# A change to a kernel

A Trainium2 kernel in Tile. Each change is traced through the code before it is run; then its result is given, and at the end why.

## The inputs

From the reference program:

~~~python
kernel_name = 'mk_gnn_preln_d2_gnn_r8_4a794c'
~~~

The reference program's inputs, by name, type and shape:

~~~text
x: float32 [12500, 256]
src: int32 [200000]
dst: int32 [200000]
edge_weight: float32 [200000]
L0_gnn_W_P_w: float32 [256, 128]
L0_gnn_W_P_b: float32 [128]
L0_gnn_W_pos: float32 [1, 128]
L0_gnn_q1: float32 [128, 128]
L0_gnn_k1: float32 [128, 128]
L0_gnn_v1: float32 [128, 128]
L0_gnn_ln1_s: float32 [128]
L0_gnn_ln1_b: float32 [128]
L0_gnn_q2: float32 [128, 128]
L0_gnn_k2: float32 [128, 128]
L0_gnn_v2: float32 [128, 128]
L0_gnn_ln2_s: float32 [128]
L0_gnn_ln2_b: float32 [128]
L0_gnn_inv_w: float32 [128, 256]
L0_gnn_inv_b: float32 [256]
L1_gnn_w_nbr: float32 [256, 256]
L1_gnn_w_own: float32 [256, 256]
L1_gnn_bias: float32 [256]
~~~

## The kernel

This version passes the check below. Parts that the changes do not touch are left out, as marked.

~~~python
import concourse.bass as bass
import concourse.tile as tile
from concourse import mybir
from concourse.masks import make_identity
from concourse._compat import with_exitstack
F32 = mybir.dt.float32
BF16 = mybir.dt.bfloat16
I32 = mybir.dt.int32
AF = mybir.ActivationFunctionType
OP = mybir.AluOpType
AX = mybir.AxisListType
EN = mybir.EngineType
PSUM = bass.MemoryType.PSUM
DRAM = bass.MemoryType.DRAM
P = 128
N = 12500
E = 200000
D = 128
GD = 256
HEAD = 8
HD = D // HEAD
AW = D + HEAD
NT = -(-N // P)
EC = -(-E // P)
ELAST = E - (P - 1) * EC
K = 4
LEAST = K - 1
RC = 16
NCOL = -(-max((NT - 1) * LEAST + -(-E // P), (E + NT * (P - 1)) // P) // RC) * RC
MAIN = 1616
SB, SEEN, STEP, FAR = 2, 3, 8, 1392
SEEN_ALL = NT * SEEN
NCOL_A = -(-(SEEN_ALL + FAR) // 16) * 16
MOST = STEP - 1
SLOPE, SLACK = 14.25, 4.0
CG = -(-NCOL // P)
RN = RC + RC // K
LG = 11
W = 1 << LG
# ... lines 40 to 47 left out
HI, LO, CB = -(-NT // 8), 8, 9
HPARTS = 7
HC = -(-EC // (CB * HPARTS)) * CB
# ... lines 51 to 54 left out
def gnn_kernel(ctx, tc, x, src, dst, edge_weight, wp_w, wp_b, w_pos, q1, k1, v1, ln1_s, ln1_b,
               q2, k2, v2, ln2_s, ln2_b, inv_w, inv_b, w_nbr, w_own, bias, out):
    nc = tc.nc
    const = ctx.enter_context(tc.tile_pool(name="const", bufs=1))
    dram = ctx.enter_context(tc.tile_pool(name="dram", bufs=1, space=DRAM))
    ident = const.tile([P, P], F32, name="ident")
    make_identity(nc, ident)
    iota_f = const.tile([P, P], F32, name="iota_f")
    with tc.tile_pool(name="first", bufs=1) as first:
        iota_i = first.tile([P, P], I32, name="iota_i")
# ... lines 65 to 70 left out
    ones = const.tile([P, P], F32, name="ones")
    nc.vector.memset(ones, 1.0)
    upto = const.tile([P, P], F32, name="upto")
    nc.gpsimd.affine_select(out=upto, in_=ones, compare_op=OP.is_ge, fill=0.0, base=0,
                            pattern=[[1, P]], channel_multiplier=-1)
    part_neg = const.tile([P, SB], F32, name="part_neg")
    for b in range(SB):
        nc.vector.tensor_scalar(part_neg[:, b:b + 1], part_f, -1.0, float(-b * P), op0=OP.mult, op1=OP.add)
# ... lines 79 to 82 left out
    none_row = const.tile([1, GD], BF16, name="none_row")
# ... lines 84 to 88 left out
    bits = const.tile([P, 8], I32, name="bits")
    for b in range(8):
        nc.vector.tensor_scalar(bits[:, b:b + 1], part_i, b, 1, op0=OP.logical_shift_right,
                                op1=OP.bitwise_and)
    turn = const.tile([P, 16], F32, name="turn")
    nc.vector.tensor_scalar(turn[:, 0:8], bits, -2.0, 1.0, op0=OP.mult, op1=OP.add)
    nc.vector.tensor_mul(turn[:, 8:15], turn[:, 0:7], turn[:, 1:8])
    def row(ap, n, name, pool=const):
        t = pool.tile([P, n], F32, name=name)
        nc.scalar.dma_start(t, bass.AP(tensor=ap.tensor, offset=ap.offset, ap=[[0, P], [1, n]]))
        return t
    def qkv_of(pool, layer):
        t = pool.tile([P, 3, D], F32, name=f"qkv{layer}")
        for j, w in enumerate(((q1, k1, v1), (q2, k2, v2))[layer]):
            nc.scalar.dma_start(t[:, j, :], w)
# ... lines 104 to 117 stand in the diff
    other_d = dram.tile([P, W], BF16, name="other")
    come_d = [dram.tile([E + P, 1], F32, name=f"come{i}") for i in range(3)]
    plan_d = [dram.tile([P, NCOL], F32, name=f"plan{i}") for i in range(3)]
    keep = ctx.enter_context(tc.tile_pool(name="keep", bufs=1))
    idx_a = keep.tile([P, NCOL_A], I32, name="idx_a")
    place_a = keep.tile([P, NCOL_A], F32, name="place_a")
    def rows_of(t):
        return min(P, N - t * P)
    def load_columns(dest, field, none):
        nc.vector.memset(dest, none)
        full = P - 1
        nc.sync.dma_start(dest[:full, 0:EC], field[0:full * EC].rearrange("(p c) -> p c", c=EC))
        nc.sync.dma_start(dest[full:P, 0:ELAST], field[full * EC:E][None, :])
    def count_tiles(pool, psum, key, shift, room, kinds=1):
        low = LO * kinds
        cross = psum.tile([P, CB * LO * 2], F32, name="small", tag="turned")
        nb = HC // CB
        planes = [r.bitcast(BF16)[:, 0:n * HC] for r, n in zip(room, (HI, low))]
        for part in range(HPARTS):
            have = min(HC, EC - part * HC)
# ... lines 138 to 140 left out
            nc.vector.tensor_scalar(ti[:, 0:have], key[:, part * HC:part * HC + have], shift, 128 * kinds - 1,
                                    op0=OP.logical_shift_right, op1=OP.bitwise_and)
            for n, down, mask, hot in ((HI, 3, 15, planes[0]), (low, 0, LO - 1, planes[1])):
                digit = pool.tile([P, HC], I32, name="digit")
                nc.vector.tensor_scalar(digit, ti, down, mask, op0=OP.logical_shift_right, op1=OP.bitwise_and)
                if n > LO and hot is planes[1]:
                    nc.vector.tensor_scalar(ti, ti, 4, LO, op0=OP.logical_shift_right, op1=OP.bitwise_and)
                    nc.vector.tensor_tensor(digit, digit, ti, op=OP.bitwise_or)
                short = pool.tile([P, HC], BF16, name="short")
                nc.vector.tensor_copy(short, digit)
                for i in range(n):
                    nc.vector.tensor_scalar(hot[:, i * HC:(i + 1) * HC], short, float(i), None, op0=OP.is_equal)
            for c in range(nb):
                nc.tensor.matmul(cross[:CB * HI, 0:CB * low], planes[0][:, c::nb], planes[1][:, c::nb],
                                 start=(part == 0 and c == 0), stop=(part == HPARTS - 1 and c == nb - 1))
            yield
        same = pool.tile([P, CB], F32, name="same")
        nc.vector.tensor_reduce(same, ident[:, 0:CB * HI].rearrange("p (h c) -> p c h", c=CB), AX.X, OP.add)
        own = pool.tile([P, LO * 2, CB], F32, name="own")
        nc.vector.tensor_mul(own[:CB * HI, 0:low], cross[:CB * HI, 0:CB * low].rearrange("p (l c) -> p l c", c=CB),
                             same[:CB * HI, None, :].to_broadcast([CB * HI, low, CB]))
        sums = pool.tile([P, LO * 2], F32, name="sums")
# ... lines 163 to 183 left out
    def columns_of(pool, psum, n, least):
# ... lines 185 to 187 left out
        cols = pool.tile([P, 1], F32, name="cols")
        nc.vector.tensor_scalar(cols, ni, float(least), None, op0=OP.max)
# ... lines 190 to 195 left out
        by = pool.tile([P, 1], F32, name="by")
        nc.vector.tensor_scalar(by, part_f, SLOPE, SLOPE + SLACK, op0=OP.mult, op1=OP.add)
        nc.vector.tensor_scalar(by, by, float(FAR), None, op0=OP.min)
# ... lines 199 to 204 left out
    def fillers(pool, dest, wide, parts):
        mask = wide.bitcast(I32)[:, 0:FILL]
        nc.vector.memset(dest, LAST)
        at = 0
        for n, want, bits_of in parts:
            for k in range(n):
                left = pool.tile([P, 1], F32, name="left")
# ... lines 212 to 219 left out
    def stage(pool, a, b, w, level, j):
# ... lines 221 to 233 left out
        mv, ov = (t.rearrange("p (g e) -> p g e", e=e) for t in (mask, old))
        nc.scalar.copy(ov, wv[:, :, 0, :])
        nc.vector.tensor_tensor(mv, lo, hi, op=OP.is_gt)
# ... lines 237 to 241 left out
    def turned(psum, a, b, final=None):
        for c in range(0, NB, K):
            pt = psum.tile([P, K, P], F32, name="turned", tag="turned")
# ... lines 245 to 252 left out
    def sort_edges(pool, psum, mine, other, weight=None, idx=None):
        short = weight is None and idx is None
# ... lines 255 to 279 left out
        if short:
            cols, ends = columns_of(pool, psum, n[:, 1:2], 1)
# ... lines 282 to 285 left out
        else:
            cols, _ = columns_of(pool, psum, n[:, 0:1], LEAST)
# ... lines 288 to 359 left out
    def plan_as_they_come(pool, psum):
# ... lines 361 to 372 left out
        room = [pool.tile([P, W], F32, name=f"room{i}") for i in range(2)]
        n = yield from count_tiles(pool, psum, key[:, 0:EC], 7, room)
        n = n[:, 0:1]
        cols, ends = columns_of(pool, psum, n, LEAST)
# ... lines 377 to 386 left out
        after = room[1][:, 0:CG * P]
# ... lines 388 to 395 left out
        tiles = pool.tile([P, CG], F32, name="tiles")
        nc.vector.tensor_copy(tiles, pc[:, :, 0])
        slot = pool.tile([P, CG], I32, name="slot")
        nc.gpsimd.iota(slot, pattern=[[P * P, CG]], base=0, channel_multiplier=P)
        at = pool.tile([P, CG], F32, name="at")
        nc.vector.tensor_tensor(at, slot, pc[:, :, 1], op=OP.add)
        begin = pool.tile([P, CG], I32, name="begin")
        nc.vector.tensor_scalar(begin, at, float(E), None, op0=OP.min)
        tiles_i = pool.tile([P, CG], I32, name="tiles_i")
        nc.vector.tensor_scalar(tiles_i, tiles, float(NT - 1), None, op0=OP.min)
        nc.vector.tensor_scalar(tiles, tiles, float(P), None, op0=OP.mult)
        yield
        near = near_d[1].rearrange("o (g a) r -> o g a r", g=CG)
        for a in range(P // RC):
            own = tiles_i[a * RC:(a + 1) * RC]
            nc.scalar.dma_start(near[0, :, a, 0:RC].rearrange("g r -> r g"), own)
            nc.scalar.dma_start(near[0, :, a, RC:].rearrange("g r -> r g"), own[::K])
        for g in range(CG):
            rows = pool.tile([P, 3, P], F32, name="rows", bufs=2)
# ... lines 415 to 423 left out
            pt = psum.tile([P, 3, P], F32, name="pt3", tag="turned")
# ... lines 425 to 435 left out
    def moments(node, y, n):
        st = node.tile([P, 6], F32, name="st")
        nc.vector.bn_stats(st[:n], y)
        mv = node.tile([P, 2], F32, name="mv", bufs=3)
        nc.vector.bn_aggr(mv[:n], st[:n])
        return mv
    def deviation(mv, n, eps):
        nc.scalar.activation(mv[:n, 1:2], mv[:n, 1:2], AF.Sqrt, bias=eps[:n])
    def mean_rstd(node, y, n, eps):
        mv = moments(node, y, n)
# ... lines 446 to 448 left out
    def relu_norm_t(node, psum, y, n):
        mv = mean_rstd(node, y, n, eps5)
        off = node.tile([P, 1], F32, name="off")
# ... lines 452 to 454 left out
        pt = psum.tile([P, 2, P], F32, name="pt", bufs=2)
# ... lines 456 to 460 left out
    def transposed(node, psum, e, n):
        pt = psum.tile([P, 2, P], F32, name="pt", bufs=2)
        nc.tensor.transpose(pt[:, 0, :n], e, ident[:n, :n])
        et = node.tile([P, P], F32, name="et")
        nc.scalar.copy(et[:, :n], pt[:, 0, :n])
        return et
    def project(node, psum, q, t, layer, e):
        n = rows_of(t)
        nc.sync.dma_start(emb_d[layer][t * P:t * P + n, :], e[:n])
        et = transposed(node, psum, e[:n], n)
# ... lines 471 to 476 left out
    def attended(node, acc, t, layer):
# ... lines 478 to 489 left out
        mv = mean_rstd(node, y[:n], n, eps6)
# ... lines 491 to 495 left out
    def embed(node, psum, wp_sb, zb, q, t):
        n = rows_of(t)
        xt = node.tile([P, GD], F32, name="xt", bufs=3)
        nc.sync.dma_start(xt[:n], x[t * P:t * P + n, :])
        ht = relu_norm_t(node, psum, xt[:n], n)
        pz = psum.tile([P, 2 * GD], F32, name="pz")
# ... lines 502 to 506 left out
    def between(node, psum, acc1, inv_sb, w2_sb, inv_b_sb, bias_sb, t):
        n = rows_of(t)
        xt = node.tile([P, GD], F32, name="xt", bufs=3)
# ... lines 510 to 513 left out
        et = transposed(node, psum, e[:n], n)
        po = psum.tile([P, 3 * D], F32, name="pq", bufs=2)
# ... lines 516 to 519 left out
        pz = psum.tile([P, 2 * GD], F32, name="pz")
# ... lines 521 to 526 left out
        for h, to in enumerate(acc1):
# ... lines 528 to 531 left out
    def chunk_tiles(near, engine):
        _, values = nc.values_load_multi_w_load_instructions(
            near, engines=[engine], min_val=0, max_val=NT - 1,
            skip_runtime_bounds_check_because="tiles are stored as NT - 1 at most")
        return values
    def add_window(acc, first, ps):
        to = acc[:, bass.ds(first, 2), :]
        nc.vector.tensor_add(to, to, ps)
    def add_window1(acc1, first, ps):
        for h, to in enumerate(acc1):
            add_window(to, first, ps[:, :, h * D:(h + 1) * D])
    def sum_up(ps, width, tiles, first, hot, rows):
        nc.tensor.matmul(ps[:, 1, :], none, none_row[:, 0:width], start=True, stop=False)
        for k in range(K):
            at = nc.s_assert_within(tiles[k] - first, 0, 1, skip_runtime_bounds_check_because=
# ... lines 547 to 553 left out
    def attention_edges(pool, psum, q, acc, idx, layer, chunks):
        for ch in chunks:
            spread = pool.tile([P, RC * P + 2 * RN], BF16, name="spread", bufs=2)
# ... lines 557 to 563 left out
            for g in range(0, RC, K2):
                kvg = pool.tile([P, K2, 2 * D], F32, name="kvg", bufs=3)
# ... lines 566 to 568 left out
                far = pool.tile([P, K2 * P], BF16, name="far", bufs=2)
                nc.scalar.activation(far, spread[:, g * P:(g + K2) * P], AF.Abs, bias=part_neg[:, 0:1])
                hot_t = pool.tile([P, K2, P], F32, name="hot_t", bufs=2)
                nc.scalar.activation(hot_t.rearrange("p k e -> p (k e)"), far, AF.Relu, bias=ones[:, 0:1], scale=-1.0)
                qe = psum.tile([P, K2, D], F32, name="qe", bufs=2)
                hot = pool.tile([P, K2, P], F32, name="hot", bufs=2)
                for k0 in range(0, K2, K):
                    ph = psum.tile([P, K, P], F32, name="ph")
                    for k in range(K):
                        nc.tensor.matmul(qe[:, k0 + k, :], hot_t[:, k0 + k, :],
                                         q[:, bass.ds(tiles[g + k0 + k], 1), :], start=True, stop=True)
                        nc.tensor.transpose(ph[:, k, :], hot_t[:, k0 + k, :], ident)
                    nc.scalar.copy(hot[:, k0:k0 + K, :], ph)
                kk, vv = kvg[:, :, 0:D], kvg[:, :, D:]
                nc.vector.tensor_mul(kk, qe, kk)
                att = pool.tile([P, K2 * HEAD], F32, name="att", bufs=2)
                nc.vector.tensor_reduce(att, kk.rearrange("p k (h d) -> p k h d", d=HD), AX.X, OP.add)
                nc.vector.tensor_scalar(att, att, 10.0, -10.0, op0=OP.min, op1=OP.max)
                ex = psum.tile([P, K2, HEAD], F32, name="ex")
                nc.scalar.activation(ex, att.rearrange("p (k h) -> p k h", h=HEAD), AF.Exp)
                nc.scalar.copy(kvg[:, :, D - HEAD:D], ex)
                nc.vector.tensor_mul(vv.rearrange("p k (h d) -> p k h d", d=HD),
                                     ex[:, :, :, None].to_broadcast([P, K2, HEAD, HD]),
                                     vv.rearrange("p k (h d) -> p k h d", d=HD))
                for k in range(0, K2, K):
                    w = (g + k) // K
                    ps = summed(psum, AW, tiles[g + k:g + k + K], tiles[RC + w], [hot[:, k + i, :] for i in range(K)],
                                [kvg[:, k + i, D - HEAD:] for i in range(K)])
                    add_window(acc, firsts[w], ps)
    def neighbour_edges(pool, psum, acc1, plan, chunks):
        for ch in chunks:
            near = pool.tile([1, RN], I32, name="near", bufs=2)
            nc.sync.dma_start(near, near_d[1][:, ch, :])
            tiles = chunk_tiles(near, EN.PE)
            firsts = chunk_tiles(near[:, RC:], EN.DVE)
            for g in range(0, RC, K):
                hg = pool.tile([P, K, GD], F32, name="hg", bufs=6)
                hot = pool.tile([P, K, P], F32, name="hot", bufs=3)
                for k in range(K):
                    c = ch * RC + g + k
                    gather(hg[:, k, :], th, plan[0].bitcast(I32)[:, c:c + 1])
                    nc.vector.tensor_scalar(hot[:, k, :], iota_f, plan[1][:, c:c + 1], plan[2][:, c:c + 1],
                                            op0=OP.is_equal, op1=OP.mult)
                ps = summed(psum, GD, tiles[g:g + K], tiles[RC + g // K], [hot[:, k, :] for k in range(K)],
                            [hg[:, k, :] for k in range(K)])
                add_window1(acc1, firsts[g // K], ps)
    def scheduled(slots, t, slot):
        for emit in slots.pop((t, slot), ()):
# ... lines 617 to 627 stand in the diff
            a = acc[:n, t, :]
# ... lines 629 to 664 stand in the diff
            pq = tiles["pq"] = slots["psum"].tile([P, 4 * P], F32, name="out_e", tag="n1")
            nc.tensor.matmul(pq[:n, 0:3 * D], tiles["et"][:, :n], qkv_sb[1].rearrange("p a b -> p (a b)"),
                             start=True, stop=True)
        def rows():
            nc.scalar.copy(q[:n, t, :], tiles["pq"][:n, 0:D])
            sb = tiles["kv"] = node.tile([P, 2 * D], F32, name="out_rows")
# ... lines 671 to 694 stand in the diff
            mv = tiles["mv"]
            nc.vector.reciprocal(mv[:n, 1:2], mv[:n, 1:2])
# ... lines 697 to 704 stand in the diff
                nc.tensor.transpose(pt[:, k, :n], tiles["c"][:n, k * P:(k + 1) * P], ident[:n, :n])
        def relu():
            ht = tiles["ht"] = node.tile([P, 2, P], F32, name="ht", bufs=1)
            nc.scalar.activation(ht[:, :, :n], tiles["pt2"][:, 0:2, :n], AF.Relu)
        def both():
            pz = tiles["pz"] = slots["psum"].tile([P, 4 * P], F32, name="out_c", tag="n2")
            for k in range(2):
                nc.tensor.matmul(pz[:n], tiles["ht"][:, k, :n], w2_sb[:, k].rearrange("p a b -> p (a b)"),
                                 start=(k == 0), stop=False)
            nc.tensor.matmul(pz[:n, GD:], ones_b[:, :n], rows3[:, 1, :], start=False, stop=True)
# ... lines 715 to 731 stand in the diff
        slots = {"at": {}, "psum": psum}
        iota_p, ex = still[:, 0:P], still[:, P:P + STEP * HEAD].rearrange("p (k h) -> p k h", h=HEAD)
        kvn = pool.tile([P, SB, 2 * D], F32, name="kvn")
# ... lines 735 to 742 stand in the diff
            def load():
                near = its["near"] = pool.tile([P, 2, SEEN * P], BF16, name="seen", bufs=2)
                for i, table in enumerate((place_d, other_d)):
                    nc.sync.dma_start(near[:, i, :], bass.AP(tensor=table.tensor, offset=table.offset + t * SEEN * P,
                                                             ap=[[0, P], [1, SEEN * P]]))
            def spread_hot():
                near = its["near"].rearrange("p a e -> p (a e)")
                far = pool.tile([P, (1 + SB) * SEEN * P], BF16, name="far")
                w = SEEN * P
                nc.scalar.activation(far[:, 0:2 * w], near, AF.Abs, bias=part_neg[:, 0:1])
                for b in range(1, SB):
                    nc.scalar.activation(far[:, (1 + b) * w:(2 + b) * w], near[:, w:], AF.Abs, bias=part_neg[:, b:b + 1])
                hot_t = its["hot_t"] = pool.tile([P, 1 + SB, SEEN, P], F32, name="hot_s")
                nc.scalar.activation(hot_t.rearrange("p a k e -> p (a k e)"), far, AF.Relu, bias=ones[:, 0:1], scale=-1.0)
            def take():
                hot_t = its["hot_t"]
                for key in "kqv":
                    to = its[key] = psum.tile([P, K, D], F32, name="qe", tag="qe", bufs=4)
                    for k in range(SEEN):
                        if key == "q":
                            nc.tensor.matmul(to[:, k, :], hot_t[:, 0, k, :], q[:, t, :], start=True, stop=True)
                            continue
                        half = slice(0, D) if key == "k" else slice(D, 2 * D)
# ... lines 766 to 790 stand in the diff
                for k in range(SEEN):
# ... lines 792 to 801 stand in the diff
            seen(t, before)
            after(slots, before, t)
        def load(i):
            spread = of["spread", i] = pool.tile([P, STEP * P + 2 * STEP], BF16, name="spread", bufs=3)
            c = SEEN_ALL + i * STEP
            nc.sync.dma_start(spread[:, 0:STEP * P],
                              bass.AP(tensor=place_d.tensor, offset=place_d.offset + c * P, ap=[[0, P], [1, STEP * P]]))
            nc.sync.dma_start(spread[0:1, STEP * P:].bitcast(I32), far_d[:, i * STEP:(i + 1) * STEP])
        def gathers(i):
            kvg = of["kvg", i] = wide.tile([P, STEP, 2 * D], F32, name="kvg", bufs=3)
# ... lines 812 to 822 stand in the diff
            of["qe", i] = []
            for k0 in range(0, STEP, K):
                qe = psum.tile([P, K, D], F32, name="qe", tag="qe", bufs=4)
                for k in range(K):
                    nc.tensor.matmul(qe[:, k, :], of["hot_t", i][:, k0 + k, :],
                                     q[:, bass.ds(of["tiles", i][k0 + k], 1), :], start=True, stop=True)
                of["qe", i].append(qe)
        def logits(i):
            kvg = of["kvg", i]
            for h, qe in enumerate(of.pop(("qe", i))):
                kk = kvg[:, h * K:(h + 1) * K, 0:D]
                nc.vector.tensor_mul(kk, qe, kk)
            att = of["att", i] = pool.tile([P, STEP * HEAD], F32, name="att", bufs=2)
            nc.vector.tensor_reduce(att, kvg[:, :, 0:D].rearrange("p k (h d) -> p k h d", d=HD), AX.X, OP.add)
            nc.vector.tensor_scalar(att, att, 10.0, -10.0, op0=OP.min, op1=OP.max)
        def exps(i):
            nc.scalar.activation(ex, of["att", i].rearrange("p (k h) -> p k h", h=HEAD), AF.Exp)
            nc.scalar.copy(of["kvg", i][:, :, D - HEAD:D], ex)
        def edge_hot(i):
            hot = of["hot", i] = wide.tile([P, STEP, P], F32, name="hot", bufs=2)
            c = SEEN_ALL + i * STEP
            nc.vector.tensor_tensor(hot, iota_p[:, None, :].to_broadcast([P, STEP, P]),
                                    place_a[:, c:c + STEP, None].to_broadcast([P, STEP, P]), op=OP.is_equal)
        def room_for(i):
            ps = of["ps", i] = psum.tile([P, 2, AW], F32, name="ps")
            nc.vector.memset(ps[:, 1, :], 0.0)
        def weighted(i):
            vv = of["kvg", i][:, :, D:].rearrange("p k (h d) -> p k h d", d=HD)
            nc.vector.tensor_mul(vv, ex[:, :, :, None].to_broadcast([P, STEP, HEAD, HD]), vv)
        def sums(i):
            ps = of["ps", i]
            tiles = of.pop(("tiles", i))
            for k, tile_of in enumerate(tiles):
                at = nc.s_assert_within(tile_of - tiles[0], 0, 1, skip_runtime_bounds_check_because=
                                        "a tile but the last has at least STEP - 1 columns, in the tiles' order")
                nc.tensor.matmul(ps[:, bass.ds(at, 1), :].rearrange("p a b -> p (a b)") if k else ps[:, 0, :],
                                 of["hot", i][:, k, :], of["kvg", i][:, k, D - HEAD:], start=(k == 0), stop=(k == STEP - 1))
        def adds(i):
            if i % 6 == 0:
                of["firsts"] = chunk_tiles(firsts[:, i:min(i + 6, steps)], EN.DVE)
            add_window(acc, of["firsts"][i % 6], of.pop(("ps", i)))
        def do(f, i, last=steps):
            if 0 <= i < last:
                f(i)
# ... lines 867 to 873 stand in the diff
                nc.sync.dma_start(place_a[:, 0:MAIN], plan_d[1][:, 0:MAIN])
            do(load, t + 4)
            if t == -4:
                for i in range(2):
# ... lines 878 to 905 stand in the diff
        steps = MAIN // K2
        of = {}
        def load(ch):
            near = of["near", ch] = pool.tile([1, RN], I32, name="near", bufs=2)
            nc.sync.dma_start(near, near_d[1][:, ch, :])
        def gathers(i):
            hg = of["hg", i] = wide.tile([P, K2, GD], F32, name="kvg", bufs=3)
            for k in range(K2):
                c = i * K2 + k
                gather(hg[:, k, :], th, plan[0][:, c:c + 1])
        def registers(i):
            near, g = of["near", i // 2], i % 2 * K2
            of["tiles", i] = chunk_tiles(near[:, g:g + K2], EN.PE)
            w = RC + i % 2 * (K2 // K)
            of["firsts", i] = chunk_tiles(near[:, w:w + K2 // K], EN.DVE)
        def edge_hot(i):
            hot = of["hot", i] = wide.tile([P, K2, P], F32, name="hot", bufs=2)
            for k in range(K2):
                c = i * K2 + k
                nc.vector.tensor_scalar(hot[:, k, :], iota_f, plan[1][:, c:c + 1], plan[2][:, c:c + 1],
                                        op0=OP.is_equal, op1=OP.mult)
        def sums(i):
            of["ps", i] = []
            for k in range(0, K2, K):
                tiles = of["tiles", i][k:k + K]
                ps = psum.tile([P, 2, GD], F32, name="ps1", tag="qe", bufs=4)
                sum_up(ps, GD, tiles, tiles[0], [of["hot", i][:, k + j, :] for j in range(K)],
                       [of["hg", i][:, k + j, :] for j in range(K)])
                of["ps", i].append(ps)
        def adds(i):
            for first, ps in zip(of["firsts", i], of["ps", i]):
                add_window1(acc1, first, ps)
# ... lines 938 to 946 stand in the diff
            if t >= 0:
                do(gathers, t + 2)
            do(edge_hot, t + 1)
            do(adds, t - 1)
            do(registers, t + 1)
            do(sums, t)
    def short_arm(q, acc, acc1):
        with tc.tile_pool(name="short", bufs=1) as wide, tc.tile_pool(name="short_p", bufs=1, space=PSUM) as psum, \
                tc.manual_schedule():
# ... lines 956 to 962 stand in the diff
                for j, w in enumerate((w_nbr, w_own)):
                    nc.scalar.dma_start(w2_sb[:, :, j, :], w.rearrange("(k p) n -> p k n", p=P))
# ... lines 965 to 975 stand in the diff
                weights = (inv_sb, w2_sb, ones_b, rows3)
                short_attention(wide, pool, psum, still, q, acc, 0,
                                lambda slots, t0, t: next_layer(node, slots, q, acc, t0, t))
                short_attention(wide, pool, psum, still, q, acc, 1,
                                lambda slots, t0, t: neighbour_rows(node, slots, weights, acc, acc1, t0, t))
            with tc.tile_pool(name="short_b", bufs=1) as pool:
                weights = pool.tile([P, MAIN], F32, name="plan2")
                nc.scalar.dma_start(weights, plan_d[2][:, 0:MAIN])
                plan = (idx_a, place_a, weights)
                short_neighbours(wide, pool, psum, acc1, plan)
            results(acc1)
    def results(acc1):
        full = NT - 1
        for h, (to, engine) in enumerate(zip(acc1, (nc.sync, nc.scalar))):
            half = slice(h * D, (h + 1) * D)
            for t in range(0, full, RC):
                k = min(RC, full - t)
                engine.dma_start(out[t * P:(t + k) * P, half].rearrange("(t p) d -> p t d", p=P), to[:, t:t + k, :])
            engine.dma_start(out[full * P:N, half], to[:N - full * P, full, :])
    def layers(q, acc, idx, chunks):
        for layer in range(2):
            with tc.tile_pool(name="edges", bufs=1) as pool, tc.tile_pool(name="epsum", bufs=1, space=PSUM) as psum:
                attention_edges(pool, psum, q, acc, idx, layer, chunks)
            with tc.tile_pool(name="node", bufs=2) as node, tc.tile_pool(name="npsum", bufs=1, space=PSUM) as npsum:
                for t in range(NT):
                    e = attended(node, acc, t, layer)
                    if layer == 0:
                        nc.gpsimd.memset(acc[:, t, :], 0.0)
                        project(node, npsum, q, t, 1, e)
                    else:
                        nc.sync.dma_start(last_d[t * P:t * P + rows_of(t), :], e[:rows_of(t)])
    def neighbours(acc1, chunks):
        with tc.tile_pool(name="plan_b", bufs=1) as bp:
# ... lines 1009 to 1011 left out
            with tc.tile_pool(name="node2", bufs=2) as node, tc.tile_pool(name="weights2", bufs=1) as wp, \
                    tc.tile_pool(name="npsum2", bufs=1, space=PSUM) as npsum:
                inv_sb = wp.tile([P, GD], F32, name="inv_sb")
                nc.scalar.dma_start(inv_sb, inv_w)
                w2_sb = wp.tile([P, 2, 2, GD], F32, name="w2_sb")
                for j, w in enumerate((w_nbr, w_own)):
                    nc.scalar.dma_start(w2_sb[:, :, j, :], w.rearrange("(k p) n -> p k n", p=P))
                inv_b_sb = row(inv_b, GD, "inv_b_sb", wp)
                bias_sb = row(bias, GD, "bias_sb", wp)
                for t in range(NT):
                    between(node, npsum, acc1, inv_sb, w2_sb, inv_b_sb, bias_sb, t)
            with tc.tile_pool(name="edges_b", bufs=1) as pool, tc.tile_pool(name="epsum_b", bufs=1, space=PSUM) as psum:
                neighbour_edges(pool, psum, acc1, plan, chunks)
        results(acc1)
    def general_arm(q, acc, acc1):
        chunks = range(NCOL // RC)
        with tc.tile_pool(name="general", bufs=1) as gp:
            idx = gp.tile([P, NCOL], I32, name="idx")
# ... lines 1030 to 1036 stand in the diff
                pass
        neighbours(acc1, chunks)
    q = keep.tile([P, NT + 1, D], F32, name="q")
    acc = keep.tile([P, NT + 1, AW], F32, name="acc")
    acc1 = (q, acc[:, :, 0:D])
    nc.gpsimd.memset(q[:, NT - 1:, :].rearrange("p a b -> p (a b)"), 0.0)
    nc.gpsimd.memset(acc.rearrange("p a b -> p (a b)"), 0.0)
    general = keep.tile([1, 1], I32, name="general")
    with tc.tile_pool(name="sort_a", bufs=1) as sp, tc.tile_pool(name="node_a", bufs=2) as node, \
            tc.tile_pool(name="come", bufs=1) as cp, tc.tile_pool(name="head", bufs=1) as hp, tc.tile_pool(name="spsum", bufs=2, space=PSUM) as spsum, \
            tc.tile_pool(name="npsum", bufs=1, space=PSUM) as npsum, \
            tc.tile_pool(name="cpsum", bufs=1, space=PSUM) as cpsum:
        for _ in sort_edges(sp, spsum, src, dst):
            pass
        qkv_sb[0] = qkv_of(hp, 0)
        wp_sb = hp.tile([P, 2, D], F32, name="wp_sb")
        nc.scalar.dma_start(wp_sb, wp_w.rearrange("(k p) n -> p k n", p=P))
        zb = row(wp_b, D, "zb", hp)
        nc.vector.tensor_add(zb, zb, row(w_pos, D, "pos_row", hp))
        for t in range(NT):
# ... lines 1057 to 1060 left out
        nc.tensor.matmul(pb[0:1], ones[:, 0:1], bad, start=True, stop=True)
        any_bad = cp.tile([1, 1], F32, name="any_bad")
        nc.vector.tensor_reduce(any_bad, pb[0:1], AX.X, OP.add)
        nc.vector.tensor_scalar(general, any_bad, 0.0, None, op0=OP.is_gt)
    _, (value,) = nc.values_load_multi_w_load_instructions(
        general, min_val=0, max_val=1, skip_runtime_bounds_check_because="it is the result of a comparison")
    with tc.If(value > 0) as which:
        general_arm(q, acc, acc1)
    with which.Else():
        short_arm(q, acc, acc1)
# ... lines 1071 to 1073 left out
_OUTS = [((N, GD), 'float32')]
def kernel(**inputs):
# ... lines 1076 to 1082 left out
    for name in _INS:
        a = _np.ascontiguousarray(inputs[name])
        arrays[f"in_{name}_dram"] = a
        args.append(nc.dram_tensor(f"in_{name}_dram", a.shape, _mybir.dt.from_np(a.dtype), kind="ExternalInput").ap())
    for i, (shape, dtype) in enumerate(_OUTS):
        dt = _mybir.dt.from_np(_np.dtype(dtype))
        args.append(nc.dram_tensor(f"out_{i}_dram", shape, dt, kind="ExternalOutput").ap())
# ... lines 1090 to 1094 left out
~~~

## The check

Each version is built for the chip and then run in the instruction-level simulator with its race detector on. The run must end, and the outputs must be finite and agree with the reference within bounds. A version can fail by a data race, a semaphore race, a deadlock, NaN or inf, wrong values, a read of memory that it has not written, or a refusal by the build. The simulator fills memory that was never written with NaN and refuses most reads of bytes that still belong to an earlier tile. Tile gives a tile its slot at its first write; tiles of one tag take their slots in the order in which the code first writes them, while other ready work may be reordered; a deadlock over slots is found when the kernel is built.

## Change 1, to the kernel above

~~~diff
--- before.py
+++ after.py
@@ -104,14 +104,20 @@
         return t
     qkv_sb = [None, None]
     ln_sb = []
-    def layer_rows(pool):
+    def column(ap, name, pool):
+        t = pool.tile([P, 1], F32, name=name)
+        nc.scalar.dma_start(t, bass.AP(tensor=ap.tensor, offset=ap.offset, ap=[[1, P], [1, 1]]))
+        return t
+    def layer_rows(pool, short):
         qkv_sb[1] = qkv_of(pool, 1)
-        ln_sb[:] = [(row(s, D, f"lns{i}", pool), row(b, D, f"lnb{i}", pool))
+        ln_sb[:] = [(row(s, D, f"lns{i}", pool), row(b, D, f"lnb{i}", pool)) if i == 0 or not short else
+                    (column(s, f"lns{i}", pool), column(b, f"lnb{i}", pool))
                     for i, (s, b) in enumerate(((ln1_s, ln1_b), (ln2_s, ln2_b)))]
     tkv = [dram.tile([N, 2 * D], F32, name=f"tkv{i}") for i in range(2)]
     th = dram.tile([N, GD], F32, name="th")
     emb_d = [dram.tile([NT * P, D], F32, name=f"emb{i}") for i in range(2)]
     last_d = dram.tile([NT * P, D], F32, name="last")
+    res_d = dram.tile([NT * P, GD], F32, name="res")
     place_d = dram.tile([P, W], BF16, name="place_d")
     near_d = [dram.tile([1, CG * P // RC, RN], I32, name=f"near{i}") for i in range(2)]
     far_d = dram.tile([1, FAR], I32, name="far")
@@ -617,11 +623,21 @@
             emit()
     def at_work(slots, t):
         return any(when >= t for when, _ in slots)
+    def even(t):
+        return t + t % 2
+    def next_free(slots, name, t):
+        t = slots[name] = max(t, slots.get(name, t - 1) + 1)
+        return t
+    def put(slots, *works):
+        for when, slot, emit in works:
+            slots["at"].setdefault((when, slot), []).append(emit)
     def attended_later(node, slots, acc, t0, t, layer):
         n = rows_of(t)
         tiles = {}
+        t1 = even(t0 + 1)
+        to = next_free(slots, "turn_e", t1 + 2)
         def load():
-            e = tiles["e"] = node.tile([P, D], F32, name="e", bufs=3)
+            e = tiles["e"] = node.tile([P, D], F32, name="e", bufs=4)
             nc.sync.dma_start(e[:n], emb_d[layer][t * P:t * P + n, :])
         def whole():
             e = tiles["e"]
@@ -629,36 +645,42 @@
             den = node.tile([P, HEAD], F32, name="den")
             nc.vector.tensor_scalar(den[:n], a[:, 0:HEAD], 1e-8, None, op0=OP.add)
             nc.vector.reciprocal(den[:n], den[:n])
-            y = node.tile([P, D], F32, name="y", bufs=1)
+            y = tiles["y"] = node.tile([P, D], F32, name="y", bufs=3)
             nc.vector.tensor_mul(y[:n].rearrange("p (h d) -> p h d", d=HD),
                                  a[:, HEAD:].rearrange("p (h d) -> p h d", d=HD),
                                  den[:n, :, None].to_broadcast([n, HEAD, HD]))
             if layer == 0:
                 nc.vector.memset(acc[:, t, :], 0.0)
             nc.vector.tensor_add(y[:n], y[:n], e[:n])
-            tiles["y"], tiles["mv"] = y, moments(node, y[:n], n)
+            tiles["mv"] = moments(node, y[:n], n)
         def root():
             deviation(tiles["mv"], n, eps6)
         def normal():
             e, y, mv = (tiles[k] for k in ("e", "y", "mv"))
             nc.vector.reciprocal(mv[:n, 1:2], mv[:n, 1:2])
-            nc.vector.tensor_scalar(y[:n], y[:n], mv[:n, 0:1], mv[:n, 1:2], op0=OP.subtract, op1=OP.mult)
-            scale, bias = ln_sb[layer]
-            nc.vector.tensor_mul(y[:n], y[:n], scale[:n])
-            nc.vector.tensor_add(e[:n], y[:n], bias[:n])
+            if layer == 0:
+                scale, bias = ln_sb[0]
+                nc.vector.scalar_tensor_tensor(y[:n], y[:n], mv[:n, 0:1], scale[:n], op0=OP.subtract, op1=OP.mult)
+                nc.vector.scalar_tensor_tensor(e[:n], y[:n], mv[:n, 1:2], bias[:n], op0=OP.mult, op1=OP.add)
+            else:
+                nc.vector.tensor_scalar(y[:n], y[:n], mv[:n, 0:1], mv[:n, 1:2], op0=OP.subtract, op1=OP.mult)
         def turn_e():
             pt = tiles["pt"] = slots["psum"].tile([P, 4, P], F32, name="turn_e", tag="n1")
-            nc.tensor.transpose(pt[:, 0, :n], tiles["e"][:n], ident[:n, :n])
+            nc.tensor.transpose(pt[:, 0, :n], tiles["ey"[layer]][:n], ident[:n, :n])
         def copy_e():
             et = tiles["et"] = node.tile([P, P], F32, name="et", bufs=1)
-            nc.scalar.copy(et[:, :n], tiles["pt"][:, 0, :n])
-        for when, slot, emit in ((t0 - 2, "load", load), (t0, "dve", whole), (t0 + 1, "act2", root),
-                                 (t0 + 1, "dve", normal), (t0 + 2, "pe", turn_e), (t0 + 2, "act2", copy_e)):
-            slots["at"].setdefault((when, slot), []).append(emit)
-        return tiles
+            pt = tiles["pt"][:, 0, :n]
+            if layer == 0:
+                nc.scalar.copy(et[:, :n], pt)
+            else:
+                scale, bias = ln_sb[1]
+                nc.scalar.activation(et[:, :n], pt, AF.Identity, bias=bias, scale=scale)
+        put(slots, (t0 - 2, "load", load), (t0, "dve_late", whole), (t1, "act_root", root),
+            (t1 + 1, "dve_late", normal), (to, "pe_turn", turn_e), (to, "act_turn", copy_e))
+        return tiles, to
     def next_layer(node, slots, q, acc, t0, t):
         n = rows_of(t)
-        tiles = attended_later(node, slots, acc, t0, t, 0)
+        tiles, t1 = attended_later(node, slots, acc, t0, t, 0)
         def keep_e():
             nc.sync.dma_start(emb_d[1][t * P:t * P + n, :], tiles["e"][:n])
         def qkv():
@@ -671,24 +693,28 @@
             nc.scalar.copy(sb[:n], tiles["pq"][:n, D:3 * D])
         def store():
             nc.sync.dma_start(tkv[1][t * P:t * P + n, :], tiles["kv"][:n])
-        for when, slot, emit in ((t0 + 1, "store", keep_e), (t0 + 2, "pe2", qkv), (t0 + 3, "act", rows),
-                                 (t0 + 3, "store", store)):
-            slots["at"].setdefault((when, slot), []).append(emit)
+        put(slots, (t1 - 1, "store", keep_e), (t1, "pe_out", qkv), (t1 + 1, "act_out", rows), (t1 + 1, "store", store))
     def neighbour_rows(node, slots, weights, acc, acc1, t0, t):
         n = rows_of(t)
         inv_sb, w2_sb, ones_b, rows3 = weights
-        tiles = attended_later(node, slots, acc, t0, t, 1)
+        tiles, t1 = attended_later(node, slots, acc, t0, t, 1)
+        t2 = even(t1 + 1)
+        t3 = next_free(slots, "turn_c", t2 + 2)
         def load():
-            xt = tiles["xt"] = node.tile([P, GD], F32, name="xt", bufs=3)
+            xt = tiles["xt"] = node.tile([P, GD], F32, name="xt", bufs=2)
             nc.sync.dma_start(xt[:n], x[t * P:t * P + n, :])
         def outwards():
             po = tiles["po"] = slots["psum"].tile([P, 4 * P], F32, name="out_e", tag="n1")
             nc.tensor.matmul(po[:n, 0:GD], tiles["et"][:, :n], inv_sb, start=True, stop=False)
+            nc.tensor.matmul(po[:n, 0:GD], ident[:n, :n], tiles["xt"][:n], start=False, stop=False)
             nc.tensor.matmul(po[:n, 0:GD], ones_b[:, :n], rows3[:, 0, :], start=False, stop=True)
+        def copy_all():
+            y = tiles["all"] = node.tile([P, GD], F32, name="all", bufs=3)
+            nc.scalar.copy(y[:n], tiles["po"][:n, 0:GD])
+        def keep_all():
+            nc.sync.dma_start(res_d[t * P:t * P + n, :], tiles["all"][:n])
         def whole():
-            xt = tiles["xt"]
-            nc.vector.tensor_add(xt[:n], tiles["po"][:n, 0:GD], xt[:n])
-            tiles["mv"] = moments(node, xt[:n], n)
+            tiles["mv"] = moments(node, tiles["all"][:n], n)
         def root():
             deviation(tiles["mv"], n, eps5)
         def normal():
@@ -697,8 +723,8 @@
             off = tiles["off"] = node.tile([P, 1], F32, name="off")
             nc.vector.tensor_scalar(off[:n], mv[:n, 0:1], mv[:n, 1:2], -1.0, op0=OP.mult, op1=OP.mult)
         def centred():
-            c = tiles["c"] = node.tile([P, GD], F32, name="c", bufs=1)
-            nc.scalar.activation(c[:n], tiles["xt"][:n], AF.Identity, bias=tiles["off"][:n], scale=tiles["mv"][:n, 1:2])
+            c = tiles["c"] = node.tile([P, GD], F32, name="c", bufs=2)
+            nc.scalar.activation(c[:n], tiles["all"][:n], AF.Identity, bias=tiles["off"][:n], scale=tiles["mv"][:n, 1:2])
         def turn_c():
             pt = tiles["pt2"] = slots["psum"].tile([P, 4, P], F32, name="turn_c", tag="n2")
             for k in range(2):
@@ -715,17 +741,14 @@
         def rows():
             h = tiles["h"] = node.tile([P, GD], F32, name="out_rows")
             nc.scalar.copy(h[:n], tiles["pz"][:n, 0:GD])
-        def own():
             for h, to in enumerate(acc1):
-                nc.vector.tensor_add(to[:n, t, :], tiles["pz"][:n, GD + h * D:GD + (h + 1) * D],
-                                     tiles["xt"][:n, h * D:(h + 1) * D])
+                nc.scalar.copy(to[:n, t, :], tiles["pz"][:n, GD + h * D:GD + (h + 1) * D])
         def store():
             nc.sync.dma_start(th[t * P:t * P + n, :], tiles["h"][:n])
-        for when, slot, emit in ((t0 + 2, "load", load), (t0 + 2, "pe2", outwards), (t0 + 3, "dve1", whole),
-                                 (t0 + 4, "act2", root), (t0 + 4, "dve", normal), (t0 + 5, "act", centred),
-                                 (t0 + 5, "pe", turn_c), (t0 + 5, "act2", relu), (t0 + 5, "pe2", both),
-                                 (t0 + 6, "act", rows), (t0 + 6, "dve1", own), (t0 + 6, "store", store)):
-            slots["at"].setdefault((when, slot), []).append(emit)
+        put(slots, (t1 - 1, "load", load), (t1, "pe_out", outwards), (t1 + 1, "act_out", copy_all),
+            (t1 + 1, "store", keep_all), (t1 + 1, "dve_next", whole), (t2, "act_root", root), (t2 + 1, "dve_next", normal),
+            (t2 + 1, "act_root", centred), (t3, "pe_turn", turn_c), (t3, "act_turn", relu),
+            (t3, "pe_out", both), (t3 + 1, "act_out", rows), (t3 + 1, "store", store))
     def short_attention(wide, pool, psum, still, q, acc, layer, after):
         steps = FAR // STEP
         of = {}
@@ -735,8 +758,6 @@
         nc.sync.dma_start(kvn, tkv[layer][0:SB * P, :].rearrange("(b p) d -> p b d", p=P))
         firsts = pool.tile([1, steps], I32, name="firsts")
         nc.sync.dma_start(firsts, far_d[:, ::STEP])
-        def put(when, slot, emit):
-            slots["at"].setdefault((when, slot), []).append(emit)
         def seen(t, t0):
             cols = slice(t * SEEN, (t + 1) * SEEN)
             its = {}
@@ -766,25 +787,26 @@
                         for b in range(SB):
                             nc.tensor.matmul(to[:, k, :], hot_t[:, 1 + b, k, :], kvn[:, b, half],
                                              start=(b == 0), stop=(b == SB - 1))
+            def copy_k():
+                kk = its["kk"] = pool.tile([P, SEEN, D], F32, name="kk")
+                nc.scalar.copy(kk, its["k"][:, 0:SEEN, :])
             def logits():
-                kk = pool.tile([P, SEEN, D], F32, name="kk")
-                nc.vector.tensor_copy(kk, its["k"][:, 0:SEEN, :])
+                kk = its["kk"]
                 nc.vector.tensor_mul(kk, its["q"][:, 0:SEEN, :], kk)
                 att = its["att"] = pool.tile([P, SEEN * HEAD], F32, name="att_s")
                 nc.vector.tensor_reduce(att, kk.rearrange("p k (h d) -> p k h d", d=HD), AX.X, OP.add)
                 nc.vector.tensor_scalar(att, att, 10.0, -10.0, op0=OP.min, op1=OP.max)
+                hot = its["hot"] = pool.tile([P, SEEN, P], F32, name="hot_e")
+                nc.vector.tensor_tensor(hot, iota_p[:, None, :].to_broadcast([P, SEEN, P]),
+                                        place_a[:, cols, None].to_broadcast([P, SEEN, P]), op=OP.is_equal)
             def exps():
                 rows = its["rows"] = pool.tile([P, SEEN, AW], F32, name="rows_s")
                 nc.scalar.activation(rows[:, :, 0:HEAD], its["att"].rearrange("p (k h) -> p k h", h=HEAD), AF.Exp)
             def weighted():
                 rows = its["rows"]
-                for h in range(1):
-                    nc.vector.tensor_mul(rows[:, :, HEAD:].rearrange("p k (h d) -> p k h d", d=HD),
-                                         its["v"][:, 0:SEEN, :].rearrange("p k (h d) -> p k h d", d=HD),
-                                         rows[:, :, 0:HEAD][:, :, :, None].to_broadcast([P, SEEN, HEAD, HD]))
-                hot = its["hot"] = pool.tile([P, SEEN, P], F32, name="hot_e")
-                nc.vector.tensor_tensor(hot, iota_p[:, None, :].to_broadcast([P, SEEN, P]),
-                                        place_a[:, cols, None].to_broadcast([P, SEEN, P]), op=OP.is_equal)
+                nc.vector.tensor_mul(rows[:, :, HEAD:].rearrange("p k (h d) -> p k h d", d=HD),
+                                     its["v"][:, 0:SEEN, :].rearrange("p k (h d) -> p k h d", d=HD),
+                                     rows[:, :, 0:HEAD][:, :, :, None].to_broadcast([P, SEEN, HEAD, HD]))
             def sums():
                 ps = its["ps"] = psum.tile([P, K, D], F32, name="qe", tag="qe", bufs=4)
                 out_of = its["sum"] = ps.rearrange("p a b -> p (a b)")[:, 0:AW]
@@ -792,10 +814,9 @@
                     nc.tensor.matmul(out_of, its["hot"][:, k, :], its["rows"][:, k, :], start=(k == 0), stop=(k == SEEN - 1))
             def add():
                 nc.vector.tensor_add(acc[:, t, :], acc[:, t, :], its["sum"])
-            for when, slot, emit in ((t0 - 4, "load", load), (t0 - 2, "act2", spread_hot), (t0 - 1, "pe0", take),
-                                     (t0 - 1, "dve0", logits), (t0 - 1, "exps", exps), (t0 - 1, "dve2", weighted),
-                                     (t0 - 1, "sums", sums), (t0, "first", add)):
-                put(when, slot, emit)
+            put(slots, (t0 - 5, "load", load), (t0 - 3, "act_seen", spread_hot), (t0 - 2, "pe_seen", take),
+                (t0 - 2, "act_k", copy_k), (t0 - 2, "dve_seen", logits), (t0 - 2, "act_last", exps),
+                (t0 - 1, "dve_seen_v", weighted), (t0 - 1, "pe_sums", sums), (t0, "dve_adds", add))
         before = -1
         for t in range(NT):
             before = max(before + 1, (ends_by(t) - 1) // STEP + 1)
@@ -812,11 +833,13 @@
             for k in range(STEP):
                 c = SEEN_ALL + i * STEP + k
                 gather(kvg[:, k, :], tkv[layer], idx_a[:, c:c + 1])
+        def spread_far(i):
+            far = of["far", i] = pool.tile([P, (1 + SB) * SEEN * P], BF16, name="far")[:, 0:STEP * P]
+            nc.scalar.activation(far, of["spread", i][:, 0:STEP * P], AF.Abs, bias=part_neg[:, 0:1])
         def spread_hot(i):
-            far = pool.tile([P, (1 + SB) * SEEN * P], BF16, name="far")[:, 0:STEP * P]
-            nc.scalar.activation(far, of["spread", i][:, 0:STEP * P], AF.Abs, bias=part_neg[:, 0:1])
             hot_t = of["hot_t", i] = pool.tile([P, STEP, P], F32, name="hot_t", bufs=2)
-            nc.scalar.activation(hot_t.rearrange("p k e -> p (k e)"), far, AF.Relu, bias=ones[:, 0:1], scale=-1.0)
+            nc.scalar.activation(hot_t.rearrange("p k e -> p (k e)"), of.pop(("far", i)), AF.Relu,
+                                 bias=ones[:, 0:1], scale=-1.0)
         def registers(i):
             of["tiles", i] = chunk_tiles(of.pop(("spread", i))[0:1, STEP * P:].bitcast(I32), EN.PE)
         def take_q(i):
@@ -867,7 +890,7 @@
         def other_work(slot):
             scheduled(slots["at"], t, slot)
         t = -4
-        while t < steps or slots["at"]:
+        while t <= steps or slots["at"]:
             other_work("load")
             if t == before and layer == 1:
                 nc.sync.dma_start(idx_a[:, 0:MAIN], plan_d[0].bitcast(I32)[:, 0:MAIN])
@@ -878,28 +901,32 @@
                     do(gathers, i)
             if t >= 0:
                 do(gathers, t + 2)
+            other_work("act_out")
+            do(spread_far, t + 2)
+            do(sums, t - 1)
+            do(logits, t)
+            do(exps, t)
             do(spread_hot, t + 2)
-            other_work("act")
-            other_work("first")
-            do(logits, t)
-            other_work("pe0")
-            other_work("dve0")
+            do(adds, t - 1)
+            other_work("dve_adds")
+            other_work("dve_seen_v")
+            other_work("dve_next")
+            other_work("pe_turn")
+            other_work("pe_seen")
+            other_work("act_turn")
+            other_work("act_k")
+            do(weighted, t)
+            do(room_for, t)
+            do(edge_hot, t)
+            other_work("pe_sums")
+            do(registers, t + 1)
             do(take_q, t + 1)
-            other_work("dve1")
-            do(exps, t)
-            other_work("exps")
-            other_work("pe")
-            do(adds, t - 1)
-            do(room_for, t)
-            do(weighted, t)
-            do(edge_hot, t + 1)
-            other_work("dve2")
-            other_work("act2")
-            do(registers, t + 2)
-            do(sums, t)
-            other_work("sums")
-            other_work("pe2")
-            other_work("dve")
+            other_work("pe_out")
+            other_work("dve_late")
+            other_work("act_root")
+            other_work("dve_seen")
+            other_work("act_seen")
+            other_work("act_last")
             other_work("store")
             t += 1
     def short_neighbours(wide, pool, psum, acc1, plan):
@@ -938,9 +965,19 @@
         def do(f, i, last=steps):
             if 0 <= i < last:
                 f(i)
+        def load_own(t):
+            xt = of["xt", t] = pool.tile([P, GD], F32, name="xt", bufs=3)
+            nc.sync.dma_start(xt[:rows_of(t)], res_d[t * P:t * P + rows_of(t), :])
+        def add_own(t):
+            n, xt = rows_of(t), of.pop(("xt", t))
+            for h, to in enumerate(acc1):
+                nc.vector.tensor_add(to[:n, t, :], to[:n, t, :], xt[:n, h * D:(h + 1) * D])
         for t in range(-4, steps + 1):
             if t % 2 == 0:
                 do(load, t // 2 + 2, steps // 2)
+                do(load_own, t // 2, NT)
+            else:
+                do(add_own, t // 2, NT)
             if t == -4:
                 for i in range(2):
                     do(gathers, i)
@@ -956,7 +993,7 @@
             still = psum.tile([P, P + STEP * HEAD], F32, name="still")
             nc.scalar.copy(still[:, 0:P], iota_f)
             with tc.tile_pool(name="short_a", bufs=1) as pool, tc.tile_pool(name="short_n", bufs=2) as node:
-                layer_rows(pool)
+                layer_rows(pool, True)
                 inv_sb = pool.tile([P, GD], F32, name="inv_sb")
                 nc.scalar.dma_start(inv_sb, inv_w)
                 w2_sb = pool.tile([P, 2, 2, GD], F32, name="w2_sb")
@@ -965,11 +1002,12 @@
                 rows3 = pool.tile([3, 2, GD], BF16, name="rows3")
                 ones_b = pool.tile([3, P], BF16, name="ones_b")
                 nc.vector.memset(ones_b, 1.0)
-                left = pool.tile([1, 2, GD], F32, name="left_b")
+                room = pool.tile([P, 1 + SB, SEEN, P], F32, name="hot_s").rearrange("p a k e -> p (a k e)")
+                left = room[0:1, 0:2 * GD].rearrange("p (a b) -> p a b", b=GD)
+                part = room[0:1, 2 * GD:3 * GD].bitcast(BF16).rearrange("p (a b) -> p a b", b=GD)
                 for i, b in enumerate((inv_b, bias)):
                     nc.scalar.dma_start(left[:, i, :], bass.AP(tensor=b.tensor, offset=b.offset, ap=[[0, 1], [1, GD]]))
                 for i in range(3):
-                    part = pool.tile([1, 2, GD], BF16, name="part_b")
                     nc.vector.tensor_copy(part, left)
                     nc.vector.tensor_sub(left, left, part)
                     nc.scalar.dma_start(rows3[i:i + 1], part)
@@ -1030,7 +1068,7 @@
             with tc.tile_pool(name="sort_c", bufs=1) as sp, tc.tile_pool(name="spsum_c", bufs=1, space=PSUM) as spsum:
                 for _ in sort_edges(sp, spsum, src, dst, idx=idx):
                     pass
-            layer_rows(gp)
+            layer_rows(gp, False)
             layers(q, acc, idx, chunks)
         with tc.tile_pool(name="sort_b", bufs=1) as sp, tc.tile_pool(name="spsum_b", bufs=1, space=PSUM) as spsum:
             for _ in sort_edges(sp, spsum, dst, src, edge_weight):
~~~

### Trace

1. Hunks in order.
 - `column`, `layer_rows(pool, short)`: ln2 as [P,1] columns in the short arm; new DRAM tile `res_d`.
 - `even`, `next_free`, `put`; `attended_later`: `e` bufs 4, `y` bufs 3, layer 1 turns `y` and applies scale and bias in `copy_e`.
 - `next_layer`, `neighbour_rows`: new times; x added by an identity matmul; `all` bufs 3 kept in `res_d`; `xt` bufs 2, `c` bufs 2; `own` becomes a ScalarE copy.
 - `seen`: `copy_k` on ScalarE, `hot_e` made earlier, `take` at t0-2.
 - `spread_far` split off; loop bound `t <= steps`; slots reordered; far `sums` one trip later.
 - `load_own`/`add_own` in `short_neighbours`; `room` aliases tag `hot_s`; two `layer_rows` calls.

2. Times. `SLOPE`, `SLACK` and the printed use of `ends_by` suggest t0 near 3, 4, 6, 8, 10, 12, 13, 15, 17, 19; the body of `ends_by` is not printed, so these are working numbers. The earliest load is at 3-5 = -2, after the loop's start at -4, so no entry is left unpopped. t1 = 4, 6, 8, 10, 12, 14, 14, 16, 18; turn_e = 6, 8, 10, 12, 14, 16, 17, 18, 20; t2 = 8, 10, 12, 14, 16, 18, 18, 20; turn_c = 10, 12, 14, 16, 18, 20, 21, 22. `slots` now holds "turn_e" and "turn_c" beside "at", but `scheduled(slots["at"], t, slot)` uses the inner dict only.

3. Does the last far step still get summed? steps = 1392/8 = 174. `do(sums, t - 1)` and `do(adds, t - 1)` run i = 173 at t = 174, which `t <= steps` admits. A tile's `whole` is in `dve_late` at t0, after `do(adds, t - 1)` and `dve_adds` of that trip. Closed by that order.

4. Space of `kvg`, bufs 3. At trip t `do(gathers, t + 2)` is written before `do(sums, t - 1)`, while t-1, t, t+1 are held. Does the fourth tile wait in a cycle? The gather waits for PE's sums(t-1). Its operands are `hot` t-1, `kvg` t-1 and `ps` t-1, all produced by trip t-1. Nothing on PE before it needs gather t+2. The wait is one-way across engines.

5. `spread`, bufs 3: `do(load, t + 4)` meets t+1, t+2, t+3 still held, as `registers(t+1)` comes later in the same trip. The SP queue waits for PE's register loads; PE up to there needs data loaded in earlier trips, and this trip's stores come later still. One-way again.

6. Tag `qe`, bufs 4. With t0 = 12 and 13, trip 11 has `take` of the latter (k, q, v), `act_k` releasing k, `pe_sums` of the former, then `take_q(12)` with two tiles: q, v, sum and two make five. The fifth waits for q, released by `logits` in `dve_seen`. That DVE work needs `kk` from `act_k`, `place_a`, and `hot_e` last read by `pe_sums`, all ahead of `take_q` on PE. `dve_late` lies before it and needs no later PE result. So PE waits for DVE, DVE does not wait for PE.

7. Tag `mv`, bufs 3, shared by both `moments` calls in layer 1. Attended tiles live [t0, t1+1], neighbour ones [turn_e+1, t2+1]: 3..5, 4..7, 6..9, 8..11 and 7..9, 9..11. At trip 9 `dve_next` runs the first tile's `normal`, then the second tile's `whole`, with 6..9, 8..11 and 7..9 held: a fourth. Is it a deadlock? The 7..9 tile's last reader is `centred` on ScalarE in `act_root` of trip 9. It needs `off` and `mv` from `normal`, which stands ahead in the same list, plus `all` and a `c` slot. ScalarE's work before it (`act_turn`, `act_k`) needs PE work whose `qe` slots were released by `dve_adds`, `dve_seen_v` and `logits(t)`, all before `dve_next`. So DVE waits for ScalarE and the wait ends.

8. Do trips 15 and 19 differ? Trip 15: held 12..15, 13..15, 13..15; the last is released by `centred`. Trip 19: 17..19 attended, neighbours 17..19 and 18..19; both `normal` calls precede the new `whole`. Same ending. In `dve_late` the older `normal` is put before the newer `whole`, so a release precedes the need. A strictly serial slot walk over all engines would stall in steps 4 to 7. What `tc.manual_schedule()` enforces is not printed; stated slot rules let other ready work go on, so no cycle is shown.

9. Other sizes. `e`: at trip 17 tiles 6, 7, 8 and the new one, four. `y`: tiles 5, 6, 7 at trip 15, three. `all`: tiles 5, 6, 7 at trip 19, three. `c`: two at 19, turned at 20 and 21. `xt`: two. `far`: `spread_far` and `spread_hot` have no other `far` between them. `seen`: two. Each fits.

10. PSUM. `n1`: `turn_e` is read by `act_turn`, `out_e` written in `pe_out`, emptied in `act_out` of the next trip before `pe_turn`. `n2` likewise, `rows` doing all three copies. Groups: `outwards` starts with start=True, then accumulates x through `ident[:n, :n]` and the bias rows; a single group in its bank. The PSUM page of the Trainium skill asks for `first_mm` on the first matmul only, and that holds.

11. Operand legality. `logits` takes q from PSUM and `kk` from SBUF, one PSUM input. `weighted` takes v from PSUM and `rows` from SBUF. `copy_e` has ScalarE read PSUM with [P,1] scale and bias; the ScalarE page gives func(scale*in+bias) with per-partition pointers, and after the transpose partitions are features, so columns are the right shape. ln1's two fused operations give ((y-mean)*scale)*rstd+bias, the same value.

12. `room`: 1152 floats wide (9 blocks of 128); `left` takes 0..511, `part` 512..767 as 512 bf16. Each is written before it is read, and the later `hot_s` tile follows through its tag.

13. The residual. `own` once added `xt`; now `rows` copies pz alone and `all` goes to `res_d`. Are all 98 tiles added back? `load_own` runs at even t = 0..194, `add_own` at odd t = 1..195; steps = 1616/8 = 202. Every tile once, after its row load, with only the n rows written. `q` and `acc` tile t are overwritten at turn_c+1, well after their last reads, which are at t0 or earlier.

14. `place_a` and `idx_a` are overwritten at t == `before`; `edge_hot(i)` ends at 173 and `seen`'s last read is two trips earlier than `before`. Closed.

15. SBUF. `y`, `e`, `all`, `c` add about 5.5 KiB; `xt`, `left_b`, `part_b`, and two ln rows take off about 5 KiB. Growth is small; the total cannot be formed.

16. Forecast: a pass. The riskiest new access is the fourth `mv` tile in `dve_next`, closed by `centred` on ScalarE releasing the older one. The remaining risk is a build that refuses the late releases of `kvg`, `spread`, `qe` and `mv`.

Verdict before the run: it passes the check (chance of passing: 64 in 100).

### Result

The version passed the check. It also gave the right result on a Trainium2 chip.

## Why change 1 passed

A near version deadlocked:

~~~text
DeadlockException: Deadlock detected!
Tile kvg_83938 (needed by I-83941, InstDMACopy from kernel.py::535) is waiting for a slot of tag 'kvg' (without tag= or offset=, a tile's tag is its name) of pool 'short' (bufs=3); all of that tag's slots are held by kvg_83595, kvg_83698, kvg_83830.
Tile et_83882 (needed by I-83883, InstTensorCopy from kernel.py::669) is waiting for a slot of tag 'et' (without tag= or offset=, a tile's tag is its name) of pool 'short_n' (bufs=1); all of that tag's slots are held by et_83880.
Tile out_e_83920 (needed by I-83921, InstMatmult from kernel.py::683) is waiting for a slot of tag 'n1' of pool 'short_p' (bufs=1); all of that tag's slots are held by turn_e_83878.
[cut]
~~~

From that version to this one (the hunks that bear on the fault; 3 others are left out):

~~~diff
--- before.py
+++ after.py
@@ -625,4 +626,7 @@
     def even(t):
         return t + t % 2
+    def next_free(slots, name, t):
+        t = slots[name] = max(t, slots.get(name, t - 1) + 1)
+        return t
     def put(slots, *works):
         for when, slot, emit in works:
@@ -632,4 +636,5 @@
         tiles = {}
         t1 = even(t0 + 1)
+        to = next_free(slots, "turn_e", t1 + 2)
         def load():
             e = tiles["e"] = node.tile([P, D], F32, name="e", bufs=4)
@@ -672,6 +677,6 @@
                 nc.scalar.activation(et[:, :n], pt, AF.Identity, bias=bias, scale=scale)
         put(slots, (t0 - 2, "load", load), (t0, "dve_late", whole), (t1, "act_root", root),
-            (t1 + 1, "dve_late", normal), (t1 + 2, "pe_turn", turn_e), (t1 + 2, "act_turn", copy_e))
-        return tiles, t1
+            (t1 + 1, "dve_late", normal), (to, "pe_turn", turn_e), (to, "act_turn", copy_e))
+        return tiles, to
     def next_layer(node, slots, q, acc, t0, t):
         n = rows_of(t)
@@ -689,10 +694,11 @@
         def store():
             nc.sync.dma_start(tkv[1][t * P:t * P + n, :], tiles["kv"][:n])
-        put(slots, (t1 + 1, "store", keep_e), (t1 + 2, "pe_out", qkv), (t1 + 3, "act_out", rows), (t1 + 3, "store", store))
+        put(slots, (t1 - 1, "store", keep_e), (t1, "pe_out", qkv), (t1 + 1, "act_out", rows), (t1 + 1, "store", store))
     def neighbour_rows(node, slots, weights, acc, acc1, t0, t):
         n = rows_of(t)
         inv_sb, w2_sb, ones_b, rows3 = weights
         tiles, t1 = attended_later(node, slots, acc, t0, t, 1)
-        t2 = even(t1 + 3)
+        t2 = even(t1 + 1)
+        t3 = next_free(slots, "turn_c", t2 + 2)
         def load():
             xt = tiles["xt"] = node.tile([P, GD], F32, name="xt", bufs=2)
@@ -738,8 +746,8 @@
         def store():
             nc.sync.dma_start(th[t * P:t * P + n, :], tiles["h"][:n])
-        put(slots, (t1 + 1, "load", load), (t1 + 2, "pe_out", outwards), (t1 + 3, "act_out", copy_all),
-            (t1 + 3, "dve_next", whole), (t2, "act_root", root), (t2 + 1, "dve_next", normal),
-            (t2 + 1, "act_root", centred), (t2 + 2, "pe_turn", turn_c), (t2 + 2, "act_turn", relu), (t2 + 2, "pe_out", both),
-            (t2 + 3, "act_out", rows), (t2 + 3, "store", store))
+        put(slots, (t1 - 1, "load", load), (t1, "pe_out", outwards), (t1 + 1, "act_out", copy_all),
+            (t1 + 1, "store", keep_all), (t1 + 1, "dve_next", whole), (t2, "act_root", root), (t2 + 1, "dve_next", normal),
+            (t2 + 1, "act_root", centred), (t3, "pe_turn", turn_c), (t3, "act_turn", relu),
+            (t3, "pe_out", both), (t3 + 1, "act_out", rows), (t3 + 1, "store", store))
     def short_attention(wide, pool, psum, still, q, acc, layer, after):
         steps = FAR // STEP
~~~

The place most easily broken is the pair of one-slot tags `n1` and `et`. With the trace's working values, two tiles have t0 = 12 and 13, and `even(t0 + 1)` is 14 for both. The near version put both `turn_e` at `t1 + 2` = 16.

One trip's order is then turn A, turn B, copy A, copy B, and out A. Turn B takes `n1` after copy A. Copy B needs the single `et`, which A holds until its matmul into `out_e`. That `out_e` needs `n1`, which turn B holds until copy B. The message shows both edges: `et_83882` waits for `et_83880`, and `out_e_83920` waits for `turn_e_83878`. Which tile pair this is, and that it is layer 0 (an `InstTensorCopy`), are likely. The `kvg` wait is likely a consequence.

The rule comes from the message and the stated first-write order of a tag.

`to = next_free(slots, "turn_e", t1 + 2)` gives 16 and 17. Trip 16 then holds A's turn, copy and out. In trip 17 `act_out` empties `out_e` before `pe_turn`. `t3 = next_free(slots, "turn_c", t2 + 2)` does the same for `n2` and `ht`: 20 and 21 instead of 20 twice. A cycle there was not run.

The trace in hindsight. The forecast was right. Step 2 decided it: it recounts as turn_e 16 and 17, turn_c 20 and 21. Step 10 closes `n1` on that spacing, but does not say that a shared trip would close a cycle with the single `et`, nor name `next_free` as the guard; step 16 picked `mv` as the riskiest access instead. The message names `et` and `n1`, plus a `kvg` wait.

The pass settles the doubts of steps 4 to 8: the late releases of `kvg`, `spread`, `qe` and `mv` build. Step 2 rested on the unprinted `ends_by`, step 8 on the unprinted manual schedule, and step 15 formed no total.

To carry over. When per-tile work is rounded onto shared trips, check whether two tiles can land on one trip, and walk their first writes through each one-slot tag that the stages pass between, here `n1` and `et`.
